# A change to a kernel

A Trainium2 kernel in raw Bass. Each change is traced through the code before it is run; then its result is given, and at the end why.

## The inputs

From the reference program:

~~~python
kernel_name = 'mk_macaron_d1_jaxref_r8_d026f2'
~~~

The reference program's inputs, by name, type and shape:

~~~text
L0_attn_x: float32 [16, 256, 128]
L0_attn_Wq: float32 [128, 128]
L0_attn_Wk: float32 [128, 128]
L0_attn_Wv: float32 [128, 128]
L0_attn_Wo: float32 [128, 128]
L0_ffn_ln1_scale: float32 [128]
L0_ffn_ln1_shift: float32 [128]
L0_ffn_wq: float32 [128, 128]
L0_ffn_wk: float32 [128, 128]
L0_ffn_wv: float32 [128, 128]
L0_ffn_wo: float32 [128, 128]
L0_ffn_bo: float32 [128]
L0_ffn_ln2_scale: float32 [128]
L0_ffn_ln2_shift: float32 [128]
L0_ffn_gate_w: float32 [128, 8]
L0_ffn_w1: float32 [8, 128, 256]
L0_ffn_w2: float32 [8, 128, 256]
L0_ffn_w3: float32 [8, 256, 128]
~~~

## The kernel

This version passes the check below. Parts that the changes do not touch are left out, as marked.

~~~python
from contextlib import ExitStack
import concourse.bass as bass
from concourse import mybir
F32 = mybir.dt.float32
F16 = mybir.dt.float16
BF16 = mybir.dt.bfloat16
U32 = mybir.dt.uint32
ALU = mybir.AluOpType
ACT = mybir.ActivationFunctionType
AX = mybir.AxisListType
P = 128
B = 16
T = 2
NT = B * T
H = 16
HD = P // H
G = 4
S = G
GH = H // G
LOADS = 16 * 5
VC = 2 * HD + 1
E = 8
HID = 256
HC = HID // P
CH = 4
EPS = 1e-5
STATS = (range(0, 6), range(6, 14), range(14, NT))
BIG = -1e30
class Chain:
    def __init__(self, eng, sem, base):
        self.eng, self.sem, self.base, self.n = eng, sem, base, 0
    def link(self, ins):
        ins.then_inc(self.sem, 1)
        self.n += 1
        self.eng.wait_ge(self.sem, self.base + self.n)
    def end(self, n):
        assert self.n == n, (self.n, n)
def tile_at(array, b):
    return array[:, b, :, :]
def build(nc, x, Wq, Wk, Wv, Wo, ln1_s, ln1_b, wq, wk, wv, wo, bo, ln2_s, ln2_b, gate_w, w1, w2, w3, out):
    ctx = ExitStack()
    def sb(name, shape, dt=F32):
        return ctx.enter_context(nc.sbuf_tensor(name, shape, dt))
    with ctx:
# ... lines 45 to 48 left out
        gates = sb("gates", [P, NT, E])
        route = sb("route", [P, NT, E])
        top = sb("top", [P, NT, 8])
        topi = sb("topi", [P, NT, 8], U32)
        topf = sb("topf", [P, NT, 2])
        prob = sb("prob", [P, NT, 3])
        onehot = sb("onehot", [P, NT, E])
# ... lines 56 to 68 left out
        iota_e = sb("iota_e", [P, E])
# ... lines 70 to 85 left out
        pf = sb("pf", [P, 2, 3, GH, P])
        p_hi = sb("p_hi", [P, 2, 3, GH, P], F16)
        p_lo = sb("p_lo", [P, 2, 3, GH, P], F16)
# ... lines 89 to 107 left out
        banks_n = ctx.enter_context(nc.psum_tensor("banks_n", [P, 3, 512], F32))
        banks_t = ctx.enter_context(nc.psum_tensor("banks_t", [P, 3, 512], F32))
        bank_pv = ctx.enter_context(nc.psum_tensor("bank_pv", [P, 512], F32))
        mx = ctx.enter_context(nc.psum_tensor("bank_mx", [P, 512], F32))
        psum = [banks_n[:, n, :] for n in range(3)] + [banks_t[:, n, :] for n in range(3)]
        def sem(name):
            return ctx.enter_context(nc.semaphore(name))
        x_in, w_in, consts, outs, passed = [sem("tokens_in_0"), sem("tokens_in_1")], sem("w_in"), sem("consts"), sem("outs"), sem("passed")
        w12_in, w3_in, w_split = sem("w12_in"), sem("w3_in"), sem("w_split")
        weights_in = 16 * 14
        def sems(n, names):
            return {name: sem(f"{name}_{n}") for name in names.split()}
        both = ("filled emptied stats rstd xn_in hi_in v_hi turned exped p_hi_in p_lo_in pv_done pv_out cx_in cv_back "
                "cp_front ht_in v_done qk_done v_out qk_out spread_done act_spread dve_spread turn_done ")
        of_soft = both + "y_in y_bias scored negm_in masked stats2 rstd2 n2_in cp_back x_in h2_in h2_lo"
        of_linear = both + "neg_in exp_in full_in"
        phases = [dict(soft=soft, w=0 if soft else 1, back_links=4 if soft else 2,
                       **sems(n, of_soft if soft else of_linear)) for n, soft in enumerate((True, False, True))]
        mixtures = [dict(**sems(f"m{n}", "up_done silu_in hid_in hid_hi_in hid_lo_in down_done added route_in chain e_in"))
                    for n in range(2)]
        for n, ph in enumerate(phases):
            ph["qk_loaded"] = [sem(f"qk_loaded_{n}_{hf}") for hf in range(2)]
            ph["v_loaded"] = [sem(f"v_loaded_{n}_{hf}") for hf in range(2)]
        block = ctx.enter_context(nc.Block())
        def apart(eng):
            eng.sem_inc(passed, 1)
        order = ["b1", "b3", "b6", "b8"]
        def fill_no(ph, b, name):
            per = 4 if ph["soft"] else 2
            return b * per + order.index(name)
        @block.tensor
        def _(pe):
            def fill(ph, b, name):
                if not (isinstance(b, int) and b == 0 and name == "b1"):
                    pe.wait_ge(ph["emptied"], fill_no(ph, b, name))
            def front_turn(ph, b):
                pe.wait_ge(ph["xn_in"], b + 1)
                for t in range(T):
                    ins = nc.tensor.transpose(psum[0][:, t * P:(t + 1) * P], xn[:, t, :], ident[:, :])
                ins.then_inc(ph["turn_done"], 1)
            def front_v(ph, b):
                pe.wait_ge(ph["ht_in"], b + 1)
                if not (isinstance(b, int) and b == 0):
                    pe.wait_ge(ph["v_out"], b)
                for t in range(T):
                    ins = nc.tensor.matmul(psum[1][:, t * P:(t + 1) * P], ht[:, t * P:(t + 1) * P], w_v[ph["w"]][:, :],
                                           start=(t == 0), stop=True, skip_group_check=True)
                ins.then_inc(ph["v_done"], 1)
            def front_qk(ph, b):
                if not (isinstance(b, int) and b == 0):
                    pe.wait_ge(ph["qk_out" if ph["soft"] else "full_in"], b)
                for k in range(2):
                    ins = nc.tensor.matmul(psum[2][:, k * 256:(k + 1) * 256], w_qk[ph["w"]][:, k, :], ht[:, :],
                                           start=(k == 0), stop=True, skip_group_check=True)
                ins.then_inc(ph["qk_done"], 1)
# ... lines 163 to 180 left out
            def front_step(ph, b, buf, first=False, last=False):
                front_v(ph, b)
                front_qk(ph, b)
                if not last:
                    front_turn(ph, b + 1)
                if not first:
                    front_spread(ph, b - 1, 1 - buf)
            def front(ph):
                front_turn(ph, 0)
                front_step(ph, 0, 0, first=True)
                with pe.Fori(1, B - 1, 2) as b:
                    front_step(ph, b, 1)
                    front_step(ph, b + 1, 0)
                front_step(ph, B - 1, 1, last=True)
                front_spread(ph, B - 1, 1)
                pe.wait_ge(ph["act_spread"], 3 * B)
                pe.wait_ge(ph["dve_spread"], B)
            def back_turn(ph, b):
                pe.wait_ge(ph["cx_in"], b + 1)
                fill(ph, b, "b1")
                for t in range(T):
                    ins = nc.tensor.transpose(mx[:, t * P:(t + 1) * P], cx[:, t, :], ident[:, :])
                ins.then_inc(ph["filled"], 1)
            def back_wo(ph, b):
                fill(ph, b, "b3")
                for t in range(T):
                    ins = nc.tensor.matmul(mx[:, t * P:(t + 1) * P], cxt[:, t * P:(t + 1) * P], w_o[ph["w"]][:, :],
                                           start=(t == 0), stop=True, skip_group_check=True)
                ins.then_inc(ph["filled"], 1)
            def back_h2(ph, b):
                pe.wait_ge(ph["n2_in"], b + 1)
                fill(ph, b, "b6")
                for t in range(T):
                    ins = nc.tensor.transpose(mx[:, t * P:(t + 1) * P], n2[:, t, :], ident[:, :])
                ins.then_inc(ph["filled"], 1)
            def back_gate(ph, b):
                fill(ph, b, "b8")
                for t in range(T):
                    ins = nc.tensor.matmul(mx[:, t * E:(t + 1) * E], h2t[:, t * P:(t + 1) * P], gw[:, :],
                                           start=(t == 0), stop=True, skip_group_check=True)
                ins.then_inc(ph["filled"], 1)
            def natural(ph, b, g):
                if not (isinstance(b, int) and b == 0 and g == 0):
                    pe.wait_ge(ph["negm_in"], b * S + g)
                pe.wait_ge(ph["qk_loaded"][g // 2], LOADS * (b + 1))
                for c in range(2):
                    nc.tensor.matmul(banks_n[:, c, :], identb[:, :], maskb[:, :, :].rearrange("p a b -> p (a b)"),
                                     start=True, stop=False, skip_group_check=True)
                for j in range(GH):
                    for c, (tq, tk) in enumerate(((0, 0), (1, 1), (1, 0))):
                        ins = nc.tensor.matmul(banks_n[:, c, j * P:(j + 1) * P], qst[:, g, j, tq * P:(tq + 1) * P],
                                               kst[:, g, tk * P:(tk + 1) * P],
                                               start=(c == 2 and j == 0), stop=True, skip_group_check=True)
                ins.then_inc(ph["scored"], 1)
            def turned(ph, b, g):
                if ph["soft"]:
                    pe.wait_ge(ph["negm_in"], b * S + g + 1)
                else:
                    pe.wait_ge(ph["qk_loaded"][g // 2], LOADS * (b + 1))
# ... lines 240 to 247 left out
                                           start=True, stop=not ph["soft"], skip_group_check=True)
                    for j in range(GH if ph["soft"] else 0):
                        ins = nc.tensor.matmul(banks_t[:, c, j * P:(j + 1) * P],
                                               negm[:, g % 2, tq, j:j + 1].to_broadcast([P, P]), ident16[:, :],
                                               start=False, stop=True, skip_group_check=True)
                ins.then_inc(ph["turned"], 1)
            def values(ph, b, g):
                pe.wait_ge(ph["v_loaded"][g // 2], 16 * (b + 1))
                pe.wait_ge(ph["p_lo_in"], b * S + g + 1)
                if g % 2 == 0 and not (isinstance(b, int) and b == 0 and g == 0):
                    pe.wait_ge(ph["pv_out"], 2 * b + g // 2)
                for j in range(GH):
                    h = GH * g + j
                    for tq, blocks in enumerate((((0, 0),), ((0, 2), (1, 1)))):
                        o = (tq * (H // 2) + h % (H // 2)) * VC
                        todo = [(src, tk, c) for tk, c in blocks for src in (p_hi, p_lo)]
                        for i, (src, tk, c) in enumerate(todo):
                            ins = nc.tensor.matmul(bank_pv[:, o:o + VC], src[:, g % 2, c, j, :],
                                                   v_hl[:, tk, h, :], start=(i == 0), stop=(i == len(todo) - 1),
                                                   skip_group_check=True)
                ins.then_inc(ph["pv_done"], 1)
            def next_natural(ph, b, g, last):
                if ph["soft"] and g + 1 < S:
                    natural(ph, b, g + 1)
                elif ph["soft"] and not last:
                    natural(ph, b + 1, 0)
            def iteration(ph, b, place=2, last=False):
                for g in range(S):
                    next_natural(ph, b, g, last)
                    if ph["soft"] and g == 2 and place > 1:
                        back_h2(ph, b - 2)
                    if g == 3 and place > 0:
                        back_turn(ph, b - 1)
                    turned(ph, b, g)
                    if g < 2 and place > 0:
                        values(ph, b - 1, g + 2)
                    if g >= 2:
                        values(ph, b, g - 2)
                    if ph["soft"] and g == 2 and place > 1:
                        back_gate(ph, b - 2)
                    if g == 3 and place > 0:
                        back_wo(ph, b - 1)
# ... lines 290 to 308 left out
            def experts(m):
                K = E * HC
                parts = ((0, 0), (0, 1), (1, 0))
                def up(c, k):
                    e, hc = divmod(k, HC)
                    if not (isinstance(c, int) and c == 0 and k < 2):
                        pe.wait_ge(m["hid_in"], c * K + k - 1)
                    for w in range(2):
                        for i, (pw, ph_) in enumerate(parts):
                            ins = nc.tensor.matmul(psum[2 * (k % 2) + w][:, :],
                                                   w12[:, e, w, pw, hc * P:(hc + 1) * P],
                                                   h2t_all[:, ph_, bass.ds(c * CH, CH), :].rearrange("p a b -> p (a b)"),
                                                   start=(i == 0), stop=(i == 2))
                    ins.then_inc(m["up_done"], 1)
                def down(c, k):
                    e, hc = divmod(k, HC)
                    pe.wait_ge(m["hid_lo_in"], c * K + k + 1)
                    if hc == 0 and not (isinstance(c, int) and c == 0 and e < 2):
                        pe.wait_ge(m["added"], c * E + e - 1)
                    for t in range(CH):
                        for i, (phid, pw) in enumerate(parts):
                            ins = nc.tensor.matmul(psum[4 + e % 2][:, t * P:(t + 1) * P],
                                                   (hid_hi, hid_lo)[phid][:, k % 2, t * P:(t + 1) * P],
                                                   w3s[:, pw, e, hc, :],
                                                   start=(hc == 0 and t == 0 and i == 0),
                                                   stop=(hc == HC - 1 and i == 2), skip_group_check=True)
                    ins.then_inc(m["down_done"], 1)
                def chunk(c, first=False):
                    for k in range(K):
                        up(c, k)
                        if k >= 2:
                            down(c, k - 2)
                        elif not first:
                            down(c - 1, K - 2 + k)
                chunk(0, first=True)
                with pe.Fori(1, NT // CH) as c:
                    chunk(c)
                down(NT // CH - 1, K - 2)
                down(NT // CH - 1, K - 1)
# ... lines 348 to 357 left out
        def _(sc):
            def spread_out(ph, b):
                for n, (dst, half_of) in enumerate(((q_all, 0), (q_all, 1), (k_all, 0))):
                    sc.wait_ge(ph["spread_done"], 4 * b + n + 1)
                    nc.scalar.copy(dst[:, b, 2 * half_of:2 * half_of + 2, :].rearrange("p a b -> p (a b)"),
                                   psum[3 + n][:, :]).then_inc(ph["act_spread"], 1)
            def qk_high(ph, b, buf):
                sc.wait_ge(ph["qk_done"], b + 1)
                hi = qk_hi[:, buf, :, :].rearrange("p a b -> p (a b)")
                if ph["soft"]:
                    nc.scalar.copy(hi, psum[2][:, :]).then_inc(ph["hi_in"], 1)
                else:
                    if not (isinstance(b, int) and b == 0):
                        sc.wait_ge(ph["qk_out"], b)
                    nc.scalar.activation(qk_f[:, :, :].rearrange("p a b -> p (a b)"), psum[2][:, :], ACT.Exp)\
                        .then_inc(ph["exp_in"], 1)
                    sc.wait_ge(ph["full_in"], b + 1)
                    nc.scalar.copy(hi, qk_f[:, :, :].rearrange("p a b -> p (a b)")).then_inc(ph["hi_in"], 1)
            def v_high(ph, b):
                sc.wait_ge(ph["v_done"], b + 1)
                nc.scalar.copy(v_all[:, b, :, :, 0:HD], psum[1][:, 0:T * P].rearrange("p (t h d) -> p t h d", t=T, h=H))\
                    .then_inc(ph["v_hi"], 1)
            def front_step(ph, b, buf, first=False):
                v_high(ph, b)
                qk_high(ph, b, buf)
                if not first:
                    spread_out(ph, b - 1)
            def front(ph):
                front_step(ph, 0, 0, first=True)
                with sc.Fori(1, B - 1, 2) as b:
                    front_step(ph, b, 1)
                    front_step(ph, b + 1, 0)
                front_step(ph, B - 1, 1)
                spread_out(ph, B - 1)
            def exps(ph, b, g):
                sc.wait_ge(ph["turned"], b * S + g + 1)
                flat = "p a b c -> p (a b c)"
                if ph["soft"]:
                    if not (isinstance(b, int) and b == 0 and g < 2):
                        sc.wait_ge(ph["p_lo_in"], b * S + g - 1)
                    nc.scalar.activation(pf[:, g % 2, :, :, :].rearrange(flat),
                                         banks_t[:, :, :].rearrange("p a b -> p (a b)"), ACT.Exp,
                                         scale=HD ** -0.5).then_inc(ph["exped"], 1)
                else:
                    if not (isinstance(b, int) and b == 0 and g < 2):
                        sc.wait_ge(ph["pv_done"], b * S + g - 1)
                    nc.scalar.copy(p_hi[:, g % 2, :, :, :].rearrange(flat),
                                   (banks_t if g % 2 else banks_n)[:, :, :].rearrange("p a b -> p (a b)")).then_inc(ph["p_hi_in"], 1)
            def p_high(ph, b, g):
                if not ph["soft"]:
                    return
                sc.wait_ge(ph["masked"], b * S + g + 1)
                if not (isinstance(b, int) and b == 0 and g < 2):
                    sc.wait_ge(ph["pv_done"], b * S + g - 1)
                flat = "p a b c -> p (a b c)"
                nc.scalar.copy(p_hi[:, g % 2, :, :, :].rearrange(flat), pf[:, g % 2, :, :, :].rearrange(flat))\
                    .then_inc(ph["p_hi_in"], 1)
            def pv_read(ph, b, hf):
                sc.wait_ge(ph["pv_done"], b * S + 2 * (hf + 1))
                nc.scalar.copy(pv_sb[:, :, hf * 8:(hf + 1) * 8, :],
                               bank_pv[:, 0:T * 8 * VC].rearrange("p (t h d) -> p t h d", t=T, h=8))\
                    .then_inc(ph["pv_out"], 1)
            def ctx_turned(ph, b):
                sc.wait_ge(ph["filled"], fill_no(ph, b, "b1") + 1)
                nc.scalar.copy(cxt[:, :], mx[:, 0:T * P]).then_inc(ph["emptied"], 1)
            def h2_turned(ph, b):
                sc.wait_ge(ph["filled"], fill_no(ph, b, "b6") + 1)
                if not (isinstance(b, int) and b == 0):
                    sc.wait_ge(ph["h2_lo"], b)
                nc.scalar.activation(h2t[:, :], mx[:, 0:T * P], ACT.Identity,
                                     scale=ln[:, 2:3], bias=ln[:, 3:4]).then_inc(ph["h2_in"], 1)
                nc.scalar.activation(h2t_all[:, 0, bass.ds(2 * b, 2), :].rearrange("p a b -> p (a b)"),
                                     mx[:, 0:T * P], ACT.Identity, scale=ln[:, 2:3], bias=ln[:, 3:4])\
                    .then_inc(ph["emptied"], 1)
            def gates_out(ph, b):
                sc.wait_ge(ph["filled"], fill_no(ph, b, "b8") + 1)
                nc.scalar.copy(gates[:, bass.ds(2 * b, 2), :].rearrange("p a b -> p (a b)"), mx[:, 0:T * E])\
                    .then_inc(ph["emptied"], 1)
            def iteration(ph, b, place=2, last=False):
                for g in range(S):
                    if ph["soft"] and g == 2 and place > 1:
                        h2_turned(ph, b - 2)
                    if ph["soft"] and g == 3 and place > 1:
                        gates_out(ph, b - 2)
                    if g == 3 and place > 0:
                        ctx_turned(ph, b - 1)
                    exps(ph, b, g)
                    if g:
                        p_high(ph, b, g - 1)
                    elif place > 0:
                        p_high(ph, b - 1, S - 1)
                    if g == 1 and place > 0:
                        pv_read(ph, b - 1, 1)
                    if g == 3:
                        pv_read(ph, b, 0)
# ... lines 453 to 460 left out
                    h2_turned(ph, B - 2)
                    gates_out(ph, B - 2)
                pv_read(ph, B - 1, 1)
                ctx_turned(ph, B - 1)
                if ph["soft"]:
                    h2_turned(ph, B - 1)
                    gates_out(ph, B - 1)
            def experts(m):
                K = E * HC
                sc.wait_ge(m["route_in"], 1)
                nc.scalar.activation(prob[:, :, 0], prob[:, :, 0], ACT.Exp).then_inc(m["e_in"], 1)
                def chunk(c, first=False):
                    for k in range(K):
                        sc.wait_ge(m["up_done"], c * K + k + 1)
                        if not (first and k < 2):
                            sc.wait_ge(m["hid_in"], c * K + k - 1)
                        nc.scalar.activation(act_s[:, k % 2, :], psum[2 * (k % 2)][:, :], ACT.Silu)\
                            .then_inc(m["silu_in"], 1)
                        sc.wait_ge(m["hid_in"], c * K + k + 1)
                        if not (first and k < 2):
                            sc.wait_ge(m["down_done"], c * K + k - 1)
                        nc.scalar.copy(hid_hi[:, k % 2, :], hid[:, k % 2, :]).then_inc(m["hid_hi_in"], 1)
                chunk(0, first=True)
                with sc.Fori(1, NT // CH) as c:
                    chunk(c)
            sc.wait_ge(w_in, weights_in)
            for n, ph in enumerate(phases):
                attention(ph)
                if ph["soft"]:
                    experts(mixtures[n // 2])
        @block.vector
        def _(ve):
            def front_stats(ph, part):
                for n in STATS[part]:
                    ins = nc.vector.bn_stats(st[:, n, :], x_all[:, n // T, n % T, :])
                ins.then_inc(ph["stats"], 1)
                ve.wait_ge(ph["stats"], 2 * part + 1)
                for n in STATS[part]:
                    ins = nc.vector.bn_aggr(mv[:, n, :], st[:, n, :])
                ins.then_inc(ph["stats"], 1)
            def front_norm(ph, b):
                def of(array, t):
                    return array[:, bass.ds(T * b + t, 1)]
                for t in range(T):
                    ins = nc.vector.tensor_scalar(xn[:, t, :], x_all[:, b, t, :], of(mv[:, :, 0], t),
                                                  of(rs[:, 5 if ph["soft"] else 1, :], t), ALU.subtract, ALU.mult)
                ins.then_inc(ph["xn_in"], 1)
            def back_y(ph, b):
                def of(array, t):
                    return array[:, bass.ds(T * b + t, 1)]
                for t in range(T):
                    ins = nc.vector.tensor_scalar(yb[:, t, :], x_all[:, b, t, :], of(mv[:, :, 0], t),
                                                  of(rs[:, 1, :], t), ALU.subtract, ALU.mult)
                ins.then_inc(ph["y_in"], 1)
            def front_ht(ph, b):
                ve.wait_ge(ph["turn_done"], b + 1)
                if ph["soft"]:
                    nc.vector.tensor_scalar(ht[:, :], psum[0][:, 0:T * P], ln[:, 0:1], ln[:, 1:2], ALU.mult, ALU.add)\
                        .then_inc(ph["ht_in"], 1)
                else:
                    nc.vector.tensor_copy(ht[:, :], psum[0][:, 0:T * P]).then_inc(ph["ht_in"], 1)
            def qk_elu(ph, b):
                if ph["soft"]:
                    return
                flat = qk_f[:, :, :].rearrange("p a b -> p (a b)")
                ve.wait_ge(ph["exp_in"], b + 1)
                nc.vector.tensor_scalar(flat, flat, 1.0, None, ALU.min).then_inc(ph["neg_in"], 1)
                ve.wait_ge(ph["neg_in"], b + 1)
                nc.vector.scalar_tensor_tensor(flat, psum[2][:, :], 0.0, flat, ALU.max, ALU.add)\
                    .then_inc(ph["full_in"], 1)
            def qk_low(ph, b, buf):
                ve.wait_ge(ph["hi_in"], b + 1)
                nc.vector.tensor_tensor(qk_lo[:, buf, :, :].rearrange("p a b -> p (a b)"),
                                        psum[2][:, :] if ph["soft"] else qk_f[:, :, :].rearrange("p a b -> p (a b)"),
                                        qk_hi[:, buf, :, :].rearrange("p a b -> p (a b)"), ALU.subtract)\
                    .then_inc(ph["qk_out"], 1)
            def spread_out(ph, b):
                ve.wait_ge(ph["spread_done"], 4 * b + 4)
                nc.vector.tensor_copy(k_all[:, b, 2:4, :].rearrange("p a b -> p (a b)"), bank_pv[:, :])\
                    .then_inc(ph["dve_spread"], 1)
            def v_low(ph, b):
                ve.wait_ge(ph["v_hi"], b + 1)
                nc.vector.tensor_tensor(v_all[:, b, :, :, HD + 1:VC],
                                        psum[1][:, 0:T * P].rearrange("p (t h d) -> p t h d", t=T, h=H),
                                        v_all[:, b, :, :, 0:HD], ALU.subtract).then_inc(ph["v_out"], 1)
            def front_step(ph, b, buf, first=False, last=False, before_last=False):
                v_low(ph, b)
                if not last:
                    front_ht(ph, b + 1)
                if not (last or before_last):
                    front_norm(ph, b + 2)
                qk_elu(ph, b)
                qk_low(ph, b, buf)
                if not first:
                    spread_out(ph, b - 1)
            def front(ph):
# ... lines 557 to 559 left out
                if ph is phases[0]:
                    ve.wait_ge(x_in[1], 16)
                front_stats(ph, 1)
                ve.wait_ge(ph["rstd"], 1)
# ... lines 564 to 579 left out
            def maxima(ph, b, g):
                if not ph["soft"]:
                    return
                ve.wait_ge(ph["scored"], b * S + g + 1)
                nc.vector.tensor_reduce(negm[:, g % 2, 0, :], banks_n[:, 0, :].rearrange("p (h k) -> p h k", h=GH),
                                        AX.X, ALU.max, negate=True)
                nc.vector.tensor_reduce(negm[:, g % 2, 1, :],
                                        banks_n[:, 1:3, :].rearrange("p c (h k) -> p h c k", h=GH),
                                        AX.XY, ALU.max, negate=True).then_inc(ph["negm_in"], 1)
            def p_low(ph, b, g):
                ve.wait_ge(ph["p_hi_in"], b * S + g + 1)
                flat = "p a b c -> p (a b c)"
                lo, hi = p_lo[:, g % 2, :, :, :].rearrange(flat), p_hi[:, g % 2, :, :, :].rearrange(flat)
                if ph["soft"]:
                    nc.vector.tensor_tensor(lo, pf[:, g % 2, :, :, :].rearrange(flat), hi, ALU.subtract)\
                        .then_inc(ph["p_lo_in"], 1)
                else:
                    nc.vector.tensor_tensor(lo, (banks_t if g % 2 else banks_n)[:, :, :].rearrange("p a b -> p (a b)"), hi, ALU.subtract)\
                        .then_inc(ph["exped"], 1)
            def back_context(ph, b):
                c = Chain(ve, ph["cv_back"], b * ph["back_links"])
                ve.wait_ge(ph["pv_out"], 2 * b + 2)
                if ph["soft"]:
                    c.link(nc.vector.tensor_tensor(num[:, :, :, :], pv_sb[:, :, :, 0:HD], pv_sb[:, :, :, HD + 1:VC],
# ... lines 604 to 612 left out
            def back_add(ph, b):
                ve.wait_ge(ph["filled"], fill_no(ph, b, "b3") + 1)
                src = mx[:, 0:T * P].rearrange("p (t d) -> p t d", t=T)
                if not ph["soft"]:
                    nc.vector.tensor_tensor(x_all[:, b, :, :], src, x_all[:, b, :, :], ALU.add)\
                        .then_inc(ph["emptied"], 1)
                    return
                c = Chain(ve, ph["cv_back"], b * ph["back_links"])
                c.n = 2
                ve.wait_ge(ph["y_bias"], b + 1)
                nc.vector.tensor_tensor(y2[:, :, :], src, yb[:, :, :], ALU.add).then_inc(ph["emptied"], 1)
                ve.wait_ge(ph["emptied"], fill_no(ph, b, "b3") + 1)
                for t in range(T):
                    c.link(nc.vector.bn_stats(st2[:, t, :], y2[:, t, :]))
                apart(ve)
                nc.vector.bn_aggr(mv2[:, 0, :], st2[:, 0, :])
                nc.vector.bn_aggr(mv2[:, 1, :], st2[:, 1, :]).then_inc(ph["stats2"], 1)
                nc.vector.scalar_tensor_tensor(x_all[:, b, :, :], y2[:, :, :], 0.5, x_all[:, b, :, :],
                                               ALU.mult, ALU.add).then_inc(ph["x_in"], 1)
                c.end(ph["back_links"])
            def back_norm(ph, b):
                ve.wait_ge(ph["rstd2"], b + 1)
                for t in range(T):
                    ins = nc.vector.tensor_scalar(n2[:, t, :], y2[:, t, :], mv2[:, t, 0:1],
                                                  rs2[:, 1, t:t + 1], ALU.subtract, ALU.mult)
                ins.then_inc(ph["n2_in"], 1)
            def iteration(ph, b, place=2, last=False):
                for g in range(S):
                    if g + 1 < S:
                        maxima(ph, b, g + 1)
                    elif not last:
                        maxima(ph, b + 1, 0)
                    if g == 0 and place > 1:
                        back_add(ph, b - 2)
                    if ph["soft"] and g == 1 and place > 1:
                        back_norm(ph, b - 2)
                    if ph["soft"] and g == 1 and place > 0:
                        back_y(ph, b - 1)
                    if g == 2 and place > 0:
                        back_context(ph, b - 1)
                    if not ph["soft"]:
                        p_low(ph, b, g)
                    elif g:
                        p_low(ph, b, g - 1)
                    elif place > 0:
                        p_low(ph, b - 1, S - 1)
# ... lines 659 to 668 left out
                back_add(ph, B - 2)
                if ph["soft"]:
                    back_norm(ph, B - 2)
                    back_y(ph, B - 1)
                back_context(ph, B - 1)
                back_add(ph, B - 1)
                if ph["soft"]:
                    back_norm(ph, B - 1)
            def experts(ph, m):
                c = Chain(ve, m["chain"], 0)
                ve.wait_ge(ph["emptied"], fill_no(ph, B - 1, "b8") + 1)
                ve.wait_ge(ph["x_in"], B)
                for n in range(NT):
                    ins = nc.vector.max(top[:, n, :], gates[:, n, :])
                c.link(ins)
                for n in range(NT):
                    ins = nc.vector.max_index(topi[:, n, :], top[:, n, :], gates[:, n, :])
                nc.vector.tensor_tensor(prob[:, :, 0], top[:, :, 1], top[:, :, 0], ALU.subtract)\
                    .then_inc(m["route_in"], 1)
                c.link(ins)
                c.link(nc.vector.tensor_copy(topf[:, :, :], topi[:, :, 0:2]))
                ve.wait_ge(m["e_in"], 1)
                c.link(nc.vector.tensor_scalar(prob[:, :, 1], prob[:, :, 0], 1.0, None, ALU.add))
                c.link(nc.vector.reciprocal(prob[:, :, 1], prob[:, :, 1]))
                c.link(nc.vector.tensor_scalar(prob[:, :, 1], prob[:, :, 1], 0.5, None, ALU.mult))
                c.link(nc.vector.tensor_tensor(prob[:, :, 2], prob[:, :, 0], prob[:, :, 1], ALU.mult))
                for k, dst in ((0, route), (1, onehot)):
                    c.link(nc.vector.tensor_tensor(dst[:, :, :], iota_e[:, :].unsqueeze(1).to_broadcast([P, NT, E]),
                                                   topf[:, :, k:k + 1].to_broadcast([P, NT, E]), ALU.is_equal))
                    c.link(nc.vector.tensor_tensor(dst[:, :, :], dst[:, :, :],
                                                   prob[:, :, k + 1:k + 2].to_broadcast([P, NT, E]), ALU.mult))
                c.link(nc.vector.tensor_tensor(route[:, :, :], route[:, :, :], onehot[:, :, :], ALU.add))
                K = E * HC
                def product(cc, k):
                    ve.wait_ge(m["silu_in"], cc * K + k + 1)
                    if not (isinstance(cc, int) and cc == 0 and k < 2):
                        ve.wait_ge(m["hid_lo_in"], cc * K + k - 1)
                    nc.vector.tensor_tensor(hid[:, k % 2, :], psum[2 * (k % 2) + 1][:, :], act_s[:, k % 2, :],
                                            ALU.mult).then_inc(m["hid_in"], 1)
                def add(cc, e):
                    ve.wait_ge(m["down_done"], cc * K + HC * (e + 1))
                    if not (isinstance(cc, int) and cc == 0 and e == 0):
                        ve.wait_ge(m["added"], cc * E + e)
                    for t in range(CH):
                        y = x_all[:, :, :, :].rearrange("p b t d -> p (b t) d")[:, bass.ds(cc * CH + t, 1), :]\
                            .rearrange("p a d -> p (a d)")
                        r = route[:, bass.ds(cc * CH + t, 1), e:e + 1].rearrange("p a b -> p (a b)")
                        ins = nc.vector.scalar_tensor_tensor(y, psum[4 + e % 2][:, t * P:(t + 1) * P], r, y,
                                                             ALU.mult, ALU.add)
                    ins.then_inc(m["added"], 1)
                def chunk(cc, first=False):
                    for k in range(K):
                        product(cc, k)
                        if k >= 4 and k % 2 == 0:
                            add(cc, k // 2 - 2)
                        if k in (0, 2) and not first:
                            add(cc - 1, E - 2 + k // 2)
                chunk(0, first=True)
                with ve.Fori(1, NT // CH) as cc:
                    chunk(cc)
                add(NT // CH - 1, E - 2)
                add(NT // CH - 1, E - 1)
                ve.wait_ge(m["added"], NT // CH * E)
            ve.wait_ge(w_in, weights_in)
            ve.wait_ge(consts, 1)
            for n, ph in enumerate(phases):
                attention(ph)
                if not ph["soft"]:
                    ve.wait_ge(ph["emptied"], fill_no(ph, B - 1, "b3") + 1)
                if ph["soft"]:
                    experts(ph, mixtures[n // 2])
        @block.gpsimd
        def _(gp):
            pools = sem("pools")
            c = Chain(gp, pools, 0)
            def diag(t, fill=1.0):
                c.link(nc.gpsimd.memset(t, 0.0))
                c.link(nc.gpsimd.affine_select(out=t, in_=t, pattern=[[-1, P]], compare_op=ALU.not_equal, fill=fill,
                                               base=0, channel_multiplier=1))
# ... lines 748 to 779 left out
            def h2_low(ph, b):
                gp.wait_ge(ph["emptied"], fill_no(ph, b, "b6") + 1)
                apart(gp)
                two = bass.ds(2 * b, 2)
                flat = "p a b -> p (a b)"
                nc.gpsimd.tensor_tensor(h2t_all[:, 1, two, :].rearrange(flat), h2t[:, :],
                                        h2t_all[:, 0, two, :].rearrange(flat), ALU.subtract).then_inc(ph["h2_lo"], 1)
            def front_rstd(ph, part):
                s = slice(STATS[part][0], STATS[part][-1] + 1)
                c = Chain(gp, ph["cp_front"], part * (6 if ph["soft"] else 1))
                gp.wait_ge(ph["stats"], 2 * part + 2)
                c.link(nc.gpsimd.tensor_scalar(rs[:, 0, s], mv[:, s, 1], EPS, None, ALU.add))
                if not ph["soft"]:
                    nc.gpsimd.tensor_tensor(rs[:, 1, s], rs[:, 0, s], half[:, s], ALU.pow).then_inc(ph["rstd"], 1)
                    return
                c.link(nc.gpsimd.tensor_tensor(rs[:, 1, s], rs[:, 0, s], half[:, s], ALU.pow))
# ... lines 796 to 798 left out
                c.link(nc.gpsimd.tensor_tensor(rs[:, 4, s], rs[:, 3, s], half[:, s], ALU.pow))
                nc.gpsimd.tensor_tensor(rs[:, 5, s], rs[:, 4, s], rs[:, 1, s], ALU.mult).then_inc(ph["rstd"], 1)
            def back_bias(ph, b):
                gp.wait_ge(ph["y_in"], b + 1)
                nc.gpsimd.tensor_tensor(yb[:, :, :], yb[:, :, :], bo_b[:, :].unsqueeze(1).to_broadcast([P, T, P]),
                                        ALU.add).then_inc(ph["y_bias"], 1)
            def back_rstd(ph, b):
                c = Chain(gp, ph["cp_back"], b)
                gp.wait_ge(ph["stats2"], b + 1)
                apart(gp)
                c.link(nc.gpsimd.tensor_scalar(rs2[:, 0, :], mv2[:, :, 1], EPS, None, ALU.add))
                nc.gpsimd.tensor_tensor(rs2[:, 1, :], rs2[:, 0, :], half[:, 0:T], ALU.pow).then_inc(ph["rstd2"], 1)
            def causal(ph, b, g):
                def select(src):
                    at = src[:, g % 2, 0:2, :, :].rearrange("p a b c -> p (a b c)")
                    return nc.gpsimd.affine_select(out=at, in_=at, pattern=[[0, 2 * GH], [1, P]],
                                                   compare_op=ALU.is_ge, fill=0.0, base=0, channel_multiplier=-1)
                gp.wait_ge(ph["exped"], b * S + g + 1)
                apart(gp)
                if ph["soft"]:
                    select(pf).then_inc(ph["masked"], 1)
                else:
                    select(p_hi)
                    select(p_lo).then_inc(ph["p_lo_in"], 1)
            def iteration(ph, b, place=2):
                for g in range(S):
                    causal(ph, b, g)
                    if ph["soft"] and g == 0 and place > 1:
                        back_rstd(ph, b - 2)
                    if ph["soft"] and g == 1 and place > 0:
                        back_bias(ph, b - 1)
                    if ph["soft"] and g == 2 and place > 1:
                        h2_low(ph, b - 2)
            def experts(m):
                K = E * HC
                def chunk(cc, first=False):
                    for k in range(K):
                        gp.wait_ge(m["hid_hi_in"], cc * K + k + 1)
                        if not (first and k < 2):
                            gp.wait_ge(m["down_done"], cc * K + k - 1)
                        nc.gpsimd.tensor_tensor(hid_lo[:, k % 2, :], hid[:, k % 2, :], hid_hi[:, k % 2, :],
                                                ALU.subtract).then_inc(m["hid_lo_in"], 1)
                chunk(0, first=True)
                with gp.Fori(1, NT // CH) as cc:
                    chunk(cc)
            def attention(ph):
                for part in range(3):
                    front_rstd(ph, part)
                if ph is phases[0]:
                    split_weights()
                iteration(ph, 0, place=0)
                iteration(ph, 1, place=1)
                with gp.Fori(2, B) as b:
                    iteration(ph, b)
                if ph["soft"]:
                    back_rstd(ph, B - 2)
                    back_bias(ph, B - 1)
                    h2_low(ph, B - 2)
                    back_rstd(ph, B - 1)
                    h2_low(ph, B - 1)
            gp.wait_ge(w_in, weights_in)
            for n, ph in enumerate(phases):
                attention(ph)
                if ph["soft"]:
                    experts(mixtures[n // 2])
        @block.sync
        def _(sy):
            def load_tokens(n, bs):
                sy.dma_start(x_all[:, bs, :, :], x.rearrange("b (t p) d -> p b t d", p=P)[:, bs]).then_inc(x_in[n], 16)
            load_tokens(0, slice(0, STATS[0][-1] // T + 1))
            n = 0
            for k, (q_, k_, v_, o_) in enumerate(((wq, wk, wv, wo), (Wq, Wk, Wv, Wo))):
                for dst, src in ((w_qk[k][:, 0, :], q_), (w_qk[k][:, 1, :], k_), (w_v[k][:, :], v_), (w_o[k][:, :], o_)):
                    sy.dma_start(dst, src).then_inc(w_in, 16)
                    n += 1
            for k, src in enumerate((ln1_s, ln1_b, ln2_s, ln2_b)):
                sy.dma_start(ln[:, k:k + 1], src.rearrange("(p a) -> p a", a=1)).then_inc(w_in, 16)
                n += 1
            sy.dma_start(bo_b[:, :], bo.unsqueeze(0).to_broadcast([P, P])).then_inc(w_in, 16)
            sy.dma_start(gw[:, :], gate_w).then_inc(w_in, 16)
            n += 2
# ... lines 880 to 890 left out
            def load_qk(ph, b, hf):
                gs = slice(2 * hf, 2 * hf + 2)
                for j in range(GH):
                    rows = slice(32 * j, 32 * (j + 1))
                    sy.dma_start(qst[rows, gs, j, :], q_all[rows, b, gs, :]).then_inc(ph["qk_loaded"][hf], 16)
                sy.dma_start(kst[:, gs, :], k_all[:, b, gs, :]).then_inc(ph["qk_loaded"][hf], 16)
            def load_v(ph, b, hf):
                heads = slice(8 * hf, 8 * (hf + 1))
                sy.dma_start(v_hl[:, :, heads, :], v_all[:, b, :, heads, :]).then_inc(ph["v_loaded"][hf], 16)
            def next_v(ph, b, hf):
                sy.wait_ge(ph["pv_done"], b * S + 2 * hf + 2)
                load_v(ph, b + 1, hf)
            def next_qk(ph, b, hf):
                sy.wait_ge(ph["turned"], b * S + 2 * hf + 2)
                load_qk(ph, b + 1, hf)
# ... lines 906 to 931 left out
_INS = ["L0_attn_x", "L0_attn_Wq", "L0_attn_Wk", "L0_attn_Wv", "L0_attn_Wo", "L0_ffn_ln1_scale", "L0_ffn_ln1_shift",
        "L0_ffn_wq", "L0_ffn_wk", "L0_ffn_wv", "L0_ffn_wo", "L0_ffn_bo", "L0_ffn_ln2_scale", "L0_ffn_ln2_shift",
        "L0_ffn_gate_w", "L0_ffn_w1", "L0_ffn_w2", "L0_ffn_w3"]
def kernel(**inputs):
# ... lines 936 to 940 left out
    for name in _INS:
# ... lines 942 to 945 left out
        args.append(nc.dram_tensor(name, a.shape, F32, kind="ExternalInput").ap())
    args.append(nc.dram_tensor("out", inputs["L0_attn_x"].shape, F32, kind="ExternalOutput").ap())
# ... lines 948 to 950 left out
~~~

## The check

Each version is built for the chip and then run in the instruction-level simulator with its race detector on. The run must end, and the outputs must be finite and agree with the reference within bounds. A version can fail by a data race, a semaphore race, a deadlock, NaN or inf, wrong values, a read of memory that it has not written, or a refusal by the build. The simulator fills memory that was never written with NaN and refuses most reads of bytes that still belong to an earlier tile.

## Change 1, to the kernel above

~~~diff
--- before.py
+++ after.py
@@ -119,7 +119,7 @@
             return {name: sem(f"{name}_{n}") for name in names.split()}
         both = ("filled emptied stats rstd xn_in hi_in v_hi turned exped p_hi_in p_lo_in pv_done pv_out cx_in cv_back "
                 "cp_front ht_in v_done qk_done v_out qk_out spread_done act_spread dve_spread turn_done ")
-        of_soft = both + "y_in y_bias scored negm_in masked stats2 rstd2 n2_in cp_back x_in h2_in h2_lo"
+        of_soft = both + "y_in y_bias scored negm_in masked stats2 rstd2 n2_in cp_back x_in h2_in h2_lo p_lo2_in"
         of_linear = both + "neg_in exp_in full_in"
         phases = [dict(soft=soft, w=0 if soft else 1, back_links=4 if soft else 2,
                        **sems(n, of_soft if soft else of_linear)) for n, soft in enumerate((True, False, True))]
@@ -254,6 +254,8 @@
             def values(ph, b, g):
                 pe.wait_ge(ph["v_loaded"][g // 2], 16 * (b + 1))
                 pe.wait_ge(ph["p_lo_in"], b * S + g + 1)
+                if ph["soft"]:
+                    pe.wait_ge(ph["p_lo2_in"], b * S + g + 1)
                 if g % 2 == 0 and not (isinstance(b, int) and b == 0 and g == 0):
                     pe.wait_ge(ph["pv_out"], 2 * b + g // 2)
                 for j in range(GH):
@@ -395,6 +397,7 @@
                 if ph["soft"]:
                     if not (isinstance(b, int) and b == 0 and g < 2):
                         sc.wait_ge(ph["p_lo_in"], b * S + g - 1)
+                        sc.wait_ge(ph["p_lo2_in"], b * S + g - 1)
                     nc.scalar.activation(pf[:, g % 2, :, :, :].rearrange(flat),
                                          banks_t[:, :, :].rearrange("p a b -> p (a b)"), ACT.Exp,
                                          scale=HD ** -0.5).then_inc(ph["exped"], 1)
@@ -591,7 +594,9 @@
                 flat = "p a b c -> p (a b c)"
                 lo, hi = p_lo[:, g % 2, :, :, :].rearrange(flat), p_hi[:, g % 2, :, :, :].rearrange(flat)
                 if ph["soft"]:
-                    nc.vector.tensor_tensor(lo, pf[:, g % 2, :, :, :].rearrange(flat), hi, ALU.subtract)\
+                    two = slice(0, 2 * GH * P)
+                    nc.vector.tensor_tensor(lo[:, two], pf[:, g % 2, :, :, :].rearrange(flat)[:, two], hi[:, two],
+                                            ALU.subtract)\
                         .then_inc(ph["p_lo_in"], 1)
                 else:
                     nc.vector.tensor_tensor(lo, (banks_t if g % 2 else banks_n)[:, :, :].rearrange("p a b -> p (a b)"), hi, ALU.subtract)\
@@ -675,30 +680,31 @@
                 if ph["soft"]:
                     back_norm(ph, B - 1)
             def experts(ph, m):
-                c = Chain(ve, m["chain"], 0)
-                ve.wait_ge(ph["emptied"], fill_no(ph, B - 1, "b8") + 1)
-                ve.wait_ge(ph["x_in"], B)
-                for n in range(NT):
-                    ins = nc.vector.max(top[:, n, :], gates[:, n, :])
-                c.link(ins)
-                for n in range(NT):
-                    ins = nc.vector.max_index(topi[:, n, :], top[:, n, :], gates[:, n, :])
-                nc.vector.tensor_tensor(prob[:, :, 0], top[:, :, 1], top[:, :, 0], ALU.subtract)\
-                    .then_inc(m["route_in"], 1)
-                c.link(ins)
-                c.link(nc.vector.tensor_copy(topf[:, :, :], topi[:, :, 0:2]))
-                ve.wait_ge(m["e_in"], 1)
-                c.link(nc.vector.tensor_scalar(prob[:, :, 1], prob[:, :, 0], 1.0, None, ALU.add))
-                c.link(nc.vector.reciprocal(prob[:, :, 1], prob[:, :, 1]))
-                c.link(nc.vector.tensor_scalar(prob[:, :, 1], prob[:, :, 1], 0.5, None, ALU.mult))
-                c.link(nc.vector.tensor_tensor(prob[:, :, 2], prob[:, :, 0], prob[:, :, 1], ALU.mult))
-                for k, dst in ((0, route), (1, onehot)):
-                    c.link(nc.vector.tensor_tensor(dst[:, :, :], iota_e[:, :].unsqueeze(1).to_broadcast([P, NT, E]),
-                                                   topf[:, :, k:k + 1].to_broadcast([P, NT, E]), ALU.is_equal))
-                    c.link(nc.vector.tensor_tensor(dst[:, :, :], dst[:, :, :],
-                                                   prob[:, :, k + 1:k + 2].to_broadcast([P, NT, E]), ALU.mult))
-                c.link(nc.vector.tensor_tensor(route[:, :, :], route[:, :, :], onehot[:, :, :], ALU.add))
                 K = E * HC
+                def routing():
+                    c = Chain(ve, m["chain"], 0)
+                    ve.wait_ge(ph["emptied"], fill_no(ph, B - 1, "b8") + 1)
+                    ve.wait_ge(ph["x_in"], B)
+                    for n in range(NT):
+                        ins = nc.vector.max(top[:, n, :], gates[:, n, :])
+                    c.link(ins)
+                    for n in range(NT):
+                        ins = nc.vector.max_index(topi[:, n, :], top[:, n, :], gates[:, n, :])
+                    nc.vector.tensor_tensor(prob[:, :, 0], top[:, :, 1], top[:, :, 0], ALU.subtract)\
+                        .then_inc(m["route_in"], 1)
+                    c.link(ins)
+                    c.link(nc.vector.tensor_copy(topf[:, :, :], topi[:, :, 0:2]))
+                    ve.wait_ge(m["e_in"], 1)
+                    c.link(nc.vector.tensor_scalar(prob[:, :, 1], prob[:, :, 0], 1.0, None, ALU.add))
+                    c.link(nc.vector.reciprocal(prob[:, :, 1], prob[:, :, 1]))
+                    c.link(nc.vector.tensor_scalar(prob[:, :, 1], prob[:, :, 1], 0.5, None, ALU.mult))
+                    c.link(nc.vector.tensor_tensor(prob[:, :, 2], prob[:, :, 0], prob[:, :, 1], ALU.mult))
+                    for k, dst in ((0, route), (1, onehot)):
+                        c.link(nc.vector.tensor_tensor(dst[:, :, :], iota_e[:, :].unsqueeze(1).to_broadcast([P, NT, E]),
+                                                       topf[:, :, k:k + 1].to_broadcast([P, NT, E]), ALU.is_equal))
+                        c.link(nc.vector.tensor_tensor(dst[:, :, :], dst[:, :, :],
+                                                       prob[:, :, k + 1:k + 2].to_broadcast([P, NT, E]), ALU.mult))
+                    c.link(nc.vector.tensor_tensor(route[:, :, :], route[:, :, :], onehot[:, :, :], ALU.add))
                 def product(cc, k):
                     ve.wait_ge(m["silu_in"], cc * K + k + 1)
                     if not (isinstance(cc, int) and cc == 0 and k < 2):
@@ -719,6 +725,8 @@
                 def chunk(cc, first=False):
                     for k in range(K):
                         product(cc, k)
+                        if first and k == 3:
+                            routing()
                         if k >= 4 and k % 2 == 0:
                             add(cc, k // 2 - 2)
                         if k in (0, 2) and not first:
@@ -820,9 +828,19 @@
                 else:
                     select(p_hi)
                     select(p_lo).then_inc(ph["p_lo_in"], 1)
+            def p_low(ph, b, g):
+                gp.wait_ge(ph["p_hi_in"], b * S + g + 1)
+                flat = "p b c -> p (b c)"
+                nc.gpsimd.tensor_tensor(p_lo[:, g % 2, 2, :, :].rearrange(flat), pf[:, g % 2, 2, :, :].rearrange(flat),
+                                        p_hi[:, g % 2, 2, :, :].rearrange(flat), ALU.subtract)\
+                    .then_inc(ph["p_lo2_in"], 1)
             def iteration(ph, b, place=2):
                 for g in range(S):
                     causal(ph, b, g)
+                    if ph["soft"] and g:
+                        p_low(ph, b, g - 1)
+                    elif ph["soft"] and place > 0:
+                        p_low(ph, b - 1, S - 1)
                     if ph["soft"] and g == 0 and place > 1:
                         back_rstd(ph, b - 2)
                     if ph["soft"] and g == 1 and place > 0:
@@ -851,6 +869,7 @@
                 with gp.Fori(2, B) as b:
                     iteration(ph, b)
                 if ph["soft"]:
+                    p_low(ph, B - 1, S - 1)
                     back_rstd(ph, B - 2)
                     back_bias(ph, B - 1)
                     h2_low(ph, B - 2)
~~~

### Trace

1. Hunks in order.
   - `of_soft` gains `p_lo2_in`, so phases 0 and 2 each have one more semaphore.
   - PE `values`: in soft phases, an extra wait on `p_lo2_in` at `b * S + g + 1`.
   - ACT `exps`: in soft phases, an extra wait on `p_lo2_in` at `b * S + g - 1`.
   - VectorE `p_low`: the soft subtract covers only the first `2 * GH * P` = 1024 of 1536 elements of a slot of `p_lo`, `pf` and `p_hi`.
   - VectorE `experts`: the routing chain (`top`, `topi`, `topf`, `prob`, `route`, `onehot`; semaphores `chain`, `route_in`, `e_in`) becomes a function `routing()`.
   - VectorE `chunk`: `routing()` is called when `first and k == 3`, after `product`.
   - GpSimd: a new `p_low` on block 2 of `p_lo`, called after `causal` in `iteration`.
   - GpSimd `attention`: a last `p_low(ph, B - 1, S - 1)`.

2. The new semaphore. `both` has 25 names and the soft extras are now 13, giving 38 per soft phase and 28 for the linear one. With four loaded semaphores per phase that is 76 + 28 + 12 = 116, plus 20 for the mixtures and about ten single ones. The Trainium skill (big-picture page) gives 256 per NeuronCore, of which some are reserved, so there is likely room.

3. Coverage of `p_lo`. `pf`, `p_hi` and `p_lo` are `[P, 2, 3, GH, P]`. Flattened after the slot index, block c occupies elements 512c to 512c+511. VectorE writes 0 to 1023 (blocks 0 and 1) and GpSimd writes `p_lo[:, g % 2, 2, :, :]` (1024 to 1535). Together they cover the slot without overlap. `values` reads blocks 0, 2 and 1, and now waits for both counts before reading. No unwritten element remains.

4. Operands of the GpSimd subtract. All three are SBUF tensors: fp32 `pf`, fp16 `p_hi`, fp16 `p_lo`. GpSimd has no PSUM access, and none is asked of it. The form is that of `hid_lo`, an elementwise subtract of two SBUF inputs. Each Q7 core works on its own 16 partitions and the inputs come from ACT, not from a preceding Pool instruction, so no cross-core read arises.

5. Do the reads have an order? For (b, g), GpSimd waits `p_hi_in >= b * S + g + 1`, which ACT's `p_high` increments when it has written `p_hi`. ACT's `p_high` itself waited on `masked` for the same group, which follows `exped`, so `pf` block 2 is also complete. Causal selection touches only `0:2` of `pf`, so block 2 is never rewritten by it. The read is closed by `p_hi_in`.

6. Are slots reused too early? `pf` slot g % 2 is rewritten by `exps` at g + 2. With b = 0, g = 2 the wait is `p_lo2_in >= 1`, the increment of `p_low(0, 0)`. With b = 1, g = 0 it is `>= 3`, covering (0, 2), the last user of slot 0. The VectorE half has the same count on `p_lo_in`. For `p_lo`, the overwrite at g + 2 follows `p_hi_in` of g + 2, and that `p_high` waited `pv_done >= b * S + g' - 1` for g' = g + 2, so the matmuls on the old slot have completed. Both reuses are ordered.

7. Does the new GpSimd order stall attention? For b = 0 GpSimd runs causal 0, causal 1, p_low 0, causal 2, p_low 1, causal 3, p_low 2; in b = 1 it starts with causal (1, 0) and then p_low (0, 3). ACT runs exps 0, exps 1, p_high 0, exps 2, p_high 1, and so on. `exps` 2 needs p_low 0, which needs p_high 0, which ACT issues before `exps` 2 and which needs only causal 0. Causal 1 needs `exps` 1, also earlier. At a middle trip, b = 5, g = 0, `exps` needs count 19, which is (4, 2), issued by GpSimd in trip 4 after causal (4, 3). At the end, p_low (15, 3) brings the count to 64, which `values(15, 3)` waits for. The lines of ACT's `attention` that issue the last `p_high` are partly left out, but they are untouched. No cycle is found here.

8. The moved routing: which waits went with it? Before, VectorE's `experts` ran the `max`, `max_index` and subtract first, the subtract carrying `.then_inc(m["route_in"], 1)`, and `product` came afterwards. Now VectorE's first act in `experts` is `chunk(0, first=True)`, which calls `product(0, 0)`. Its first line is `ve.wait_ge(m["silu_in"], cc * K + k + 1)`, that is `silu_in >= 1`.

9. Who raises `silu_in`? Only ACT's `experts`, on the `ACT.Silu` activation inside `chunk`. Does ACT reach it? ACT's `experts` is printed whole and unchanged: after `K = E * HC` its first line is `sc.wait_ge(m["route_in"], 1)`, then the `Exp` on `prob` with `e_in`, and only then `chunk(0, first=True)`.

10. Who raises `route_in`? Only the subtract into `prob[:, :, 0]`, now inside `routing()`, called after `product` with k = 3. So VectorE at k = 0 waits for `silu_in` 1, held by ACT, while ACT waits for `route_in` 1, held by VectorE three products later. Values at that point are `silu_in` = 0 and `route_in` = 0. Each engine's stream meets its wait in program order and the queues are strict FIFO, so nothing later can pass.

11. Could another engine release it? PE's `up(0, 0)` and `up(0, 1)` raise `up_done` to 2, which ACT has not yet come to wait on; `up(0, 2)` waits `hid_in >= 1`, which `product(0, 0)` would raise. GpSimd waits `hid_hi_in >= 1`, raised by ACT after `hid_in`. None touches `route_in` or `silu_in`, and each mixture has its own semaphore set. The cycle is closed among ACT and VectorE, with PE and GpSimd behind it.

12. Weighing. The split of `p_lo` holds through steps 3 to 7: coverage, order and reuse are counted out, and no race or refusal was found there. The stall of step 10 is certain on every schedule and is met once phase 0's attention has ended, in the first mixture, before any output. It needs no unseen line. The forecast is a hang: VectorE at `silu_in >= 1` against ACT at `route_in >= 1`.

Verdict before the run: it deadlocks (chance of passing: 2 in 100).

### Result

The version deadlocked.

~~~text
DeadlockException: Deadlock detected!
simulate(): machine quiescent with 50 timeline(s) still parked — deadlock:
  core 0 I-10002: parked on SemWait { wait: SyncWait { sync_type: semaphore, id: 169, ant_name: Some("act_spread_1"), wait_mode: sem_ge_imm, wait_value: Some(3), wait_reg: None }, receive_overhead_ns: 0 }
  core 0 I-1280: parked on SemWait { wait: SyncWait { sync_type: semaphore, id: 215, ant_name: Some("hid_in_m0"), wait_mode: sem_ge_imm, wait_value: Some(1), wait_reg: None }, receive_overhead_ns: 29 }
~~~

## Trying a fix

Steps 8 to 11 found this fault. The printed wait for `hid_in_m0` at 1 is PE's `up(0, 2)`, which needs `product(0, 0)`. The wait for `act_spread_1` at 3 belongs to phase 1. ACT's `route_in` wait must follow its fourth trip.

~~~diff
--- before.py
+++ after.py
@@ -471,6 +471,4 @@
             def experts(m):
                 K = E * HC
-                sc.wait_ge(m["route_in"], 1)
-                nc.scalar.activation(prob[:, :, 0], prob[:, :, 0], ACT.Exp).then_inc(m["e_in"], 1)
                 def chunk(c, first=False):
                     for k in range(K):
@@ -484,4 +482,7 @@
                             sc.wait_ge(m["down_done"], c * K + k - 1)
                         nc.scalar.copy(hid_hi[:, k % 2, :], hid[:, k % 2, :]).then_inc(m["hid_hi_in"], 1)
+                        if first and k == 3:
+                            sc.wait_ge(m["route_in"], 1)
+                            nc.scalar.activation(prob[:, :, 0], prob[:, :, 0], ACT.Exp).then_inc(m["e_in"], 1)
                 chunk(0, first=True)
                 with sc.Fori(1, NT // CH) as c:
~~~

ACT now supplies `silu_in` up to 4 before it waits for `route_in`, and `product` 3 needs no more. `routing()` then gets `e_in`, and its end precedes `add(0, 0)`, the first reader of `route`. PE's first wait on `added` comes in `down(0, 4)`, after `product(0, 4)`. No count changes. The remaining risk is a hazard in the first products, which no longer follow the waits on `emptied` and `x_in`, if a left-out line relies on them. Chance of passing: 90 in 100.

The patched version passed the check.

The run confirms that the patched version completes with correct values; it was not run on a chip. The patch cures the fault and keeps both parts of the change. ACT now pauses in the first chunk for `route_in`.

"must follow its fourth trip" is too strong: `product` 3 needs only the k = 3 Silu, so the wait could stand right after it. `add(0, 0)` is the first reader of `route` outside `routing()` only. Neither hunk was tested alone.

## Why change 1 failed

The rule comes from the code: a wait needs its increment to be reachable, and each engine issues its own stream in order.

ACT's opening lines were safe in the first kernel because VectorE raised `route_in` before any `product`. Moving `routing()` behind four products removed that protection.

A chip would hang too (not run): the Trainium skill's hang page lists unsatisfiable semaphore waits as a usual cause.

The trace in hindsight. The forecast before the run was right. Step 10 decided it, and step 11 placed PE at `hid_in >= 1`, which fits the printed waiter. The recounts hold: 25 names in `both`, 38 and 28 per phase, 116 + 20 + 10 semaphores; `exps` at b = 5, g = 0 waits 19, which is (4, 2). Step 7 leaned partly on ACT's left-out `attention` lines and said so. The patched version keeps the split of `p_lo`, so the simulator accepts steps 3 to 7 there; that settles nothing about the chip.

To carry over. When a block that raises a semaphore is moved later in one engine's stream, find the other engine's wait on it and check whether the work now placed before the block depends on anything after that wait.
